# Slot ranking of the source-ordered edges done in two column ranges, with the source scatter gated per range

A Trainium2 kernel in raw Bass, reviewed for correctness before it was run.

## The reference

~~~python
import numpy as np
import jax
import jax.numpy as jnp
def _softmax(x, axis=-1):
    return jax.nn.softmax(x, axis=axis)
def _gelu(x):
    return jax.nn.gelu(x, approximate=True)
def _silu(x):
    return jax.nn.silu(x)
def _sigmoid(x):
    return jax.nn.sigmoid(x)
def _layernorm(x, axis=-1, eps=1e-05):
    m = jnp.mean(x, axis=axis, keepdims=True)
    v = jnp.var(x, axis=axis, keepdims=True)
    return (x - m) / jnp.sqrt(v + eps)
def _scatter_add(tgt, idx, src, axis=0):
    return tgt.at[idx].add(src)
def _segment_sum(src, seg, n):
    return jax.ops.segment_sum(src, seg, n)
kernel_name = 'mk_gnn_resnorm_d4_gnn_r16_85355c'
def setup_inputs(seed: int=0):
    np.random.seed(seed)
    _w = jnp.asarray
    def _rec_inputs():
        import jax
        import jax.numpy as jnp
        _gk = jax.random.key(seed)
        x = -0.0005121 + 1.001 * jax.random.normal(jax.random.fold_in(_gk, 1), (3125, 64), jnp.float32)
        _s = jax.random.randint(jax.random.fold_in(_gk, 2), (50000,), 0, 3125, jnp.int32)
        _d = jax.random.randint(jax.random.fold_in(_gk, 3), (50000,), 0, 3125, jnp.int32)
        _loop = jnp.arange(3125, dtype=jnp.int32)
        src = jnp.concatenate([_s, _d, _loop])
        dst = jnp.concatenate([_d, _s, _loop])
        _o = jnp.argsort(dst, stable=True)
        src = src[_o]
        dst = dst[_o]
        edge_attr_16 = 0.000196303 + 1.00016 * jax.random.normal(jax.random.fold_in(_gk, 11), (103125, 16), jnp.float32)
        edge_attr_64 = 1.36993e-05 + 0.999972 * jax.random.normal(jax.random.fold_in(_gk, 12), (103125, 64), jnp.float32)
        edge_attr_9 = 0.000739051 + 0.999958 * jax.random.normal(jax.random.fold_in(_gk, 13), (103125, 9), jnp.float32)
        return (x, src, dst, edge_attr_16, edge_attr_64, edge_attr_9)
    x, src, dst, edge_attr_16, edge_attr_64, edge_attr_9 = _rec_inputs()
    def _L0_gnn_setup():
        import jax, jax.numpy as jnp
        import numpy as np
        N = 3125
        E = 50000
        IN_NF = 64
        HID = 128
        OUT_NF = 64
        L = 4
        EH = HID // 2
        C = 1.0
        def _w(k, shape):
            return jax.random.normal(k, shape, dtype=jnp.float32) / np.sqrt(shape[-2]).astype(np.float32)
        key = jax.random.key(seed)
        ks = jax.random.split(key, 10)
        h = jax.random.normal(ks[0], (N, IN_NF), dtype=jnp.float32)
        edges = jax.random.randint(ks[1], (2, E), 0, N, dtype=jnp.int32)
        return {'h': h, 'edges': edges, 'W_in': _w(ks[2], (IN_NF, HID)), 'b_in': jnp.zeros((HID,), jnp.float32), 'eW1': _w(ks[3], (L, 2 * HID, EH)), 'eb1': jnp.zeros((L, EH), jnp.float32), 'eW2': _w(ks[4], (L, EH, EH)), 'eb2': jnp.zeros((L, EH), jnp.float32), 'nW1': _w(ks[5], (L, HID + EH, HID)), 'nb1': jnp.zeros((L, HID), jnp.float32), 'nW2': _w(ks[6], (L, HID, HID)), 'nb2': jnp.zeros((L, HID), jnp.float32), 'W_out': _w(ks[7], (HID, OUT_NF)), 'b_out': jnp.zeros((OUT_NF,), jnp.float32)}
    _L0_gnn_all = _L0_gnn_setup()
    _L0_gnn_in = {k: v for k, v in _L0_gnn_all.items() if k in ('W_in', 'b_in', 'eW1', 'eb1', 'eW2', 'eb2', 'nW1', 'nb1', 'nW2', 'nb2', 'W_out', 'b_out')}
    del _L0_gnn_all
    def _L1_gnn_setup():
        import jax, jax.numpy as jnp
        import numpy as np
        N, E = (625, 20000)
        D, S, HE = (64, 9, 64)
        H, DQK, DV = (8, 16, 16)
        OK, OV = (H * DQK, H * DV)
        EPS_BN = 1e-05
        def tensor_product(x_e, sh, w, C):
            acc = sh[:, 0:1] * (x_e @ C[:, 0, :])
            for s in range(1, S):
                acc = acc + sh[:, s:s + 1] * (x_e @ C[:, s, :])
            return acc * w
        def mlp2(x, w1, b1, w2, b2):
            return jax.nn.relu(x @ w1 + b1) @ w2 + b2
        key = jax.random.key(seed)
        ks = jax.random.split(key, 20)
        g = lambda k, shape, fan: jax.random.normal(k, shape, jnp.float32) / np.float32(np.sqrt(fan))
        return {'tfn_features': jax.random.normal(ks[0], (N, D), jnp.float32), 'edge_features': jax.random.normal(ks[1], (E, HE), jnp.float32), 'edge_sh': jax.random.normal(ks[2], (E, S), jnp.float32), 'Wq': g(ks[3], (D, OK), D), 'Cqk': g(ks[4], (D, S, OK), D * S), 'Cv': g(ks[5], (D, S, OV), D * S), 'k_w1': g(ks[6], (HE, HE), HE), 'k_b1': jnp.zeros((HE,), jnp.float32), 'k_w2': g(ks[7], (HE, OK), HE), 'k_b2': jnp.zeros((OK,), jnp.float32), 'v_w1': g(ks[8], (HE, HE), HE), 'v_b1': jnp.zeros((HE,), jnp.float32), 'v_w2': g(ks[9], (HE, OV), HE), 'v_b2': jnp.zeros((OV,), jnp.float32), 'W_out': g(ks[10], (OV, D), OV), 'W_self': g(ks[11], (D, D), D), 'gamma': jnp.ones((D,), jnp.float32), 'beta': jnp.zeros((D,), jnp.float32), 'edge_index': jax.random.randint(ks[12], (2, E), 0, N, dtype=jnp.int32)}
    _L1_gnn_all = _L1_gnn_setup()
    _L1_gnn_in = {k: v for k, v in _L1_gnn_all.items() if k in ('Wq', 'Cqk', 'Cv', 'k_w1', 'k_b1', 'k_w2', 'k_b2', 'v_w1', 'v_b1', 'v_w2', 'v_b2', 'W_out', 'W_self', 'gamma', 'beta')}
    del _L1_gnn_all
    def _L2_gnn_setup():
        import jax, jax.numpy as jnp
        import numpy as np
        N_NODES = 6250
        N_EDGES = 100000
        HIDDEN = 64
        EDGE_DIM = 16
        key = jax.random.key(seed)
        ks = jax.random.split(key, 9)
        x = jax.random.normal(ks[0], (N_NODES, HIDDEN), dtype=jnp.float32)
        edge_index = jax.random.randint(ks[1], (2, N_EDGES), 0, N_NODES, dtype=jnp.int32)
        edge_attr = jax.random.normal(ks[2], (N_EDGES, EDGE_DIM), dtype=jnp.float32)
        s1 = 1.0 / np.sqrt(HIDDEN * 2 + EDGE_DIM)
        s2 = 1.0 / np.sqrt(HIDDEN)
        s3 = 1.0 / np.sqrt(HIDDEN * 2)
        W1 = jax.random.uniform(ks[3], (HIDDEN * 2 + EDGE_DIM, HIDDEN), jnp.float32, -s1, s1)
        b1 = jax.random.uniform(ks[4], (HIDDEN,), jnp.float32, -s1, s1)
        W2 = jax.random.uniform(ks[5], (HIDDEN, HIDDEN), jnp.float32, -s2, s2)
        b2 = jax.random.uniform(ks[6], (HIDDEN,), jnp.float32, -s2, s2)
        W3 = jax.random.uniform(ks[7], (HIDDEN * 2, HIDDEN), jnp.float32, -s3, s3)
        b3 = jax.random.uniform(ks[8], (HIDDEN,), jnp.float32, -s3, s3)
        return {'x': x, 'edge_index': edge_index, 'edge_attr': edge_attr, 'W1': W1, 'b1': b1, 'W2': W2, 'b2': b2, 'W3': W3, 'b3': b3}
    _L2_gnn_all = _L2_gnn_setup()
    _L2_gnn_in = {k: v for k, v in _L2_gnn_all.items() if k in ('W1', 'b1', 'W2', 'b2', 'W3', 'b3')}
    del _L2_gnn_all
    def _L3_gnn_setup():
        import jax, jax.numpy as jnp
        import numpy as np
        N_NODES = 6250
        N_EDGES = 100000
        D_FEAT = 64
        key = jax.random.key(seed)
        k1, k2 = jax.random.split(key)
        x = jax.random.normal(k1, (N_NODES, D_FEAT), dtype=jnp.float32)
        edge_index = jax.random.randint(k2, (2, N_EDGES), 0, N_NODES, dtype=jnp.int64)
        return {'x': x, 'edge_index': edge_index}
    _L3_gnn_all = _L3_gnn_setup()
    _L3_gnn_in = {k: v for k, v in _L3_gnn_all.items() if k in ()}
    del _L3_gnn_all
    return {'x': x, 'src': src, 'dst': dst, 'edge_attr_16': edge_attr_16, 'edge_attr_64': edge_attr_64, 'edge_attr_9': edge_attr_9, 'L0_gnn_W_in': _L0_gnn_in['W_in'], 'L0_gnn_b_in': _L0_gnn_in['b_in'], 'L0_gnn_eW1': _L0_gnn_in['eW1'], 'L0_gnn_eb1': _L0_gnn_in['eb1'], 'L0_gnn_eW2': _L0_gnn_in['eW2'], 'L0_gnn_eb2': _L0_gnn_in['eb2'], 'L0_gnn_nW1': _L0_gnn_in['nW1'], 'L0_gnn_nb1': _L0_gnn_in['nb1'], 'L0_gnn_nW2': _L0_gnn_in['nW2'], 'L0_gnn_nb2': _L0_gnn_in['nb2'], 'L0_gnn_W_out': _L0_gnn_in['W_out'], 'L0_gnn_b_out': _L0_gnn_in['b_out'], 'L1_gnn_Wq': _L1_gnn_in['Wq'], 'L1_gnn_Cqk': _L1_gnn_in['Cqk'], 'L1_gnn_Cv': _L1_gnn_in['Cv'], 'L1_gnn_k_w1': _L1_gnn_in['k_w1'], 'L1_gnn_k_b1': _L1_gnn_in['k_b1'], 'L1_gnn_k_w2': _L1_gnn_in['k_w2'], 'L1_gnn_k_b2': _L1_gnn_in['k_b2'], 'L1_gnn_v_w1': _L1_gnn_in['v_w1'], 'L1_gnn_v_b1': _L1_gnn_in['v_b1'], 'L1_gnn_v_w2': _L1_gnn_in['v_w2'], 'L1_gnn_v_b2': _L1_gnn_in['v_b2'], 'L1_gnn_W_out': _L1_gnn_in['W_out'], 'L1_gnn_W_self': _L1_gnn_in['W_self'], 'L1_gnn_gamma': _L1_gnn_in['gamma'], 'L1_gnn_beta': _L1_gnn_in['beta'], 'L2_gnn_W1': _L2_gnn_in['W1'], 'L2_gnn_b1': _L2_gnn_in['b1'], 'L2_gnn_W2': _L2_gnn_in['W2'], 'L2_gnn_b2': _L2_gnn_in['b2'], 'L2_gnn_W3': _L2_gnn_in['W3'], 'L2_gnn_b3': _L2_gnn_in['b3']}
def reference(x, src, dst, edge_attr_16, edge_attr_64, edge_attr_9, L0_gnn_W_in, L0_gnn_b_in, L0_gnn_eW1, L0_gnn_eb1, L0_gnn_eW2, L0_gnn_eb2, L0_gnn_nW1, L0_gnn_nb1, L0_gnn_nW2, L0_gnn_nb2, L0_gnn_W_out, L0_gnn_b_out, L1_gnn_Wq, L1_gnn_Cqk, L1_gnn_Cv, L1_gnn_k_w1, L1_gnn_k_b1, L1_gnn_k_w2, L1_gnn_k_b2, L1_gnn_v_w1, L1_gnn_v_b1, L1_gnn_v_w2, L1_gnn_v_b2, L1_gnn_W_out, L1_gnn_W_self, L1_gnn_gamma, L1_gnn_beta, L2_gnn_W1, L2_gnn_b1, L2_gnn_W2, L2_gnn_b2, L2_gnn_W3, L2_gnn_b3):
    import jax
    import jax.numpy as jnp
    def _L0_gnn_ref(h, edges, W_in, b_in, eW1, eb1, eW2, eb2, nW1, nb1, nW2, nb2, W_out, b_out):
        import jax, jax.numpy as jnp
        import numpy as np
        N = 3125
        E = 50000
        IN_NF = 64
        HID = 128
        OUT_NF = 64
        L = 4
        EH = HID // 2
        C = 1.0
        def _w(k, shape):
            return jax.random.normal(k, shape, dtype=jnp.float32) / np.sqrt(shape[-2]).astype(np.float32)
        row, col = (edges[0], edges[1])
        h = h @ W_in + b_in
        def layer(hc, p):
            w1, b1, w2, b2, m1, c1, m2, c2 = p
            m = jnp.concatenate([hc[row], hc[col]], axis=1)
            m = jax.nn.silu(m @ w1 + b1)
            m = jax.nn.silu(m @ w2 + b2)
            agg = jax.ops.segment_sum(m, row, num_segments=N) * C
            z = jnp.concatenate([hc, agg], axis=1)
            z = jax.nn.silu(z @ m1 + c1)
            z = z @ m2 + c2
            return (hc + z, None)
        h, _ = jax.lax.scan(layer, h, (eW1, eb1, eW2, eb2, nW1, nb1, nW2, nb2))
        return h @ W_out + b_out
    def _L1_gnn_ref(tfn_features, edge_features, edge_sh, Wq, Cqk, Cv, k_w1, k_b1, k_w2, k_b2, v_w1, v_b1, v_w2, v_b2, W_out, W_self, gamma, beta, edge_index):
        import jax, jax.numpy as jnp
        import numpy as np
        N, E = (625, 20000)
        D, S, HE = (64, 9, 64)
        H, DQK, DV = (8, 16, 16)
        OK, OV = (H * DQK, H * DV)
        EPS_BN = 1e-05
        def tensor_product(x_e, sh, w, C):
            acc = sh[:, 0:1] * (x_e @ C[:, 0, :])
            for s in range(1, S):
                acc = acc + sh[:, s:s + 1] * (x_e @ C[:, s, :])
            return acc * w
        def mlp2(x, w1, b1, w2, b2):
            return jax.nn.relu(x @ w1 + b1) @ w2 + b2
        edge_dst, edge_src = (edge_index[0], edge_index[1])
        n = tfn_features.shape[0]
        q = (tfn_features @ Wq).reshape(n, H, DQK)
        x_dst = tfn_features[edge_dst]
        wk = mlp2(edge_features, k_w1, k_b1, k_w2, k_b2)
        wv = mlp2(edge_features, v_w1, v_b1, v_w2, v_b2)
        k = tensor_product(x_dst, edge_sh, wk, Cqk).reshape(-1, H, DQK)
        v = tensor_product(x_dst, edge_sh, wv, Cv).reshape(-1, H, DV)
        attn = jnp.einsum('ehd,ehd->eh', q[edge_src], k)
        amax = jax.ops.segment_max(attn, edge_src, num_segments=n)
        ex = jnp.exp(attn - amax[edge_src])
        denom = jax.ops.segment_sum(ex, edge_src, num_segments=n)
        alpha = ex / (denom[edge_src] + 1e-16)
        upd = jax.ops.segment_sum(v * alpha[..., None], edge_src, num_segments=n)
        upd = upd.reshape(n, OV) @ W_out
        out = tfn_features @ W_self + upd
        mu = out.mean(axis=0)
        var = out.var(axis=0)
        return (out - mu) * jax.lax.rsqrt(var + EPS_BN) * gamma + beta
    def _L2_gnn_ref(x, edge_index, edge_attr, W1, b1, W2, b2, W3, b3):
        import jax, jax.numpy as jnp
        import numpy as np
        N_NODES = 6250
        N_EDGES = 100000
        HIDDEN = 64
        EDGE_DIM = 16
        src, dst = (edge_index[0], edge_index[1])
        m_in = jnp.concatenate([x[src], x[dst], edge_attr], axis=-1)
        h = jax.nn.silu(m_in @ W1 + b1)
        messages = jax.nn.silu(h @ W2 + b2)
        agg = jax.ops.segment_sum(messages, dst, num_segments=x.shape[0])
        node_in = jnp.concatenate([x, agg], axis=-1)
        return jax.nn.silu(node_in @ W3 + b3)
    def _L3_gnn_ref(x, edge_index):
        import jax, jax.numpy as jnp
        import numpy as np
        N_NODES = 6250
        N_EDGES = 100000
        D_FEAT = 64
        from_, to_ = (edge_index[0], edge_index[1])
        n = x.shape[0]
        deg = jax.ops.segment_sum(jnp.ones_like(to_, dtype=x.dtype), to_, num_segments=n)
        deg_inv = jnp.where(deg > 0, 1.0 / jnp.sqrt(deg), 0.0)
        norm = deg_inv[from_] * deg_inv[to_]
        m_j = norm[:, None] * x[from_]
        out = jax.ops.segment_sum(m_j, to_, num_segments=n)
        return out
    edge_index = jnp.stack([src, dst])
    x = _layernorm(x + _L0_gnn_ref(x, edge_index, L0_gnn_W_in, L0_gnn_b_in, L0_gnn_eW1, L0_gnn_eb1, L0_gnn_eW2, L0_gnn_eb2, L0_gnn_nW1, L0_gnn_nb1, L0_gnn_nW2, L0_gnn_nb2, L0_gnn_W_out, L0_gnn_b_out), axis=-1)
    x = _layernorm(x + _L1_gnn_ref(x, edge_attr_64, edge_attr_9, L1_gnn_Wq, L1_gnn_Cqk, L1_gnn_Cv, L1_gnn_k_w1, L1_gnn_k_b1, L1_gnn_k_w2, L1_gnn_k_b2, L1_gnn_v_w1, L1_gnn_v_b1, L1_gnn_v_w2, L1_gnn_v_b2, L1_gnn_W_out, L1_gnn_W_self, L1_gnn_gamma, L1_gnn_beta, edge_index), axis=-1)
    x = _layernorm(x + _L2_gnn_ref(x, edge_index, edge_attr_16, L2_gnn_W1, L2_gnn_b1, L2_gnn_W2, L2_gnn_b2, L2_gnn_W3, L2_gnn_b3), axis=-1)
    x = _layernorm(x + _L3_gnn_ref(x, edge_index), axis=-1)
    return x
_drawn_inputs = setup_inputs
def setup_inputs(seed=0):
    import zlib
    import numpy as np
    out = dict(_drawn_inputs(seed))
    spreads = {'L0_gnn_b_in': (0.0, 0.1),
     'L0_gnn_eb1': (0.0, 0.1),
     'L0_gnn_eb2': (0.0, 0.1),
     'L0_gnn_nb1': (0.0, 0.499),
     'L0_gnn_nb2': (0.0, 0.368),
     'L0_gnn_b_out': (0.0, 0.8),
     'L1_gnn_k_b1': (0.0, 0.1),
     'L1_gnn_k_b2': (0.0, 0.1),
     'L1_gnn_v_b1': (0.0, 0.1),
     'L1_gnn_v_b2': (0.0, 0.1),
     'L1_gnn_gamma': (1.0, 0.2),
     'L1_gnn_beta': (0.0, 0.1)}
    factors = {}
    for name, (base, spread) in spreads.items():
        noise = np.random.default_rng([zlib.crc32(name.encode()), seed]).standard_normal(out[name].shape)
        drawn = base * np.exp(spread * noise) if base else spread * noise
        out[name] = jnp.asarray(drawn.astype(out[name].dtype))
    for name, factor in factors.items():
        out[name] = (out[name] * factor).astype(out[name].dtype)
    return out
~~~

## The kernel before

This version passed the check below.

Parts that the change does not touch are left out, as marked.

~~~python
from contextlib import ExitStack
import concourse.bass as bass
from concourse import mybir
ALU = mybir.AluOpType
ACT = mybir.ActivationFunctionType
AX = mybir.AxisListType
F32 = mybir.dt.float32
BF16 = mybir.dt.bfloat16
I32 = mybir.dt.int32
P = 128
N = 3125
NE = 103125
NB = -(-N // P)
NPAD = NB * P
W = 8
EC = -(-NE // P)
ETAIL = NE - (P - 1) * EC
SC = 13
WHOLE = ((0, P - 16), (P - 16, P - 1))
LEAD = 2
FC = 62
assert EC % SC == 0 and EC % FC == 0
def groups(per):
    return -(-((NE + NB * (per * P - 1)) // (per * P)) * per // W) * W // per
GT = 4
GE = GT * P
PER = {"s": 1, "d": 1}
TILES = {o: groups(PER[o]) * PER[o] for o in "sd"}
G = TILES["d"] // GT
D = 64
HID = 128
LAYERS = 4
AHEAD = 4
CH = 5
CHN = CH * P
HALF = CHN // 2
NCH = NB // CH
BIG = 1.0e30
NOKEY = 255
A, S = 16, 9
H, HD = 8, 16
OKV = 2 * H * HD
F_OTHER, F_KEY, F_SH, F_ATTR = 0, 1, 2, 2 + S
F_NODE = F_ATTR + A
FD = F_NODE + 1
WD = OKV + FD
CHUNK = -(-TILES["d"] // (2 * (LAYERS - 1) * GT)) * GT
KC = (S - 1) * D // P
XW = D + OKV
assert KC * P == (S - 1) * D
SQ = 4
DQ = P // SQ
assert D == 2 * DQ and KC * SQ == 2 * (S - 1)
AW = H * (HD + 1) + 1
EC8 = -(-EC // W) * W
KQ = 16
MQ = TILES["d"] // KQ
LQ = MQ * P
assert MQ * KQ == TILES["d"] and KQ * H == P
class Signal:
    def __init__(self, nc, ctx, name):
        self.sem = ctx.enter_context(nc.semaphore("s_" + name))
# ... lines 63 to 66 left out
class Turn:
# ... lines 68 to 73 left out
    def i(self, s):
        return self.t - s if self.fixed else self.t * self.u + (self.j - s)
    def buf(self, s, n=2):
        return (self.j - s) % n
    def uses(self, s, n=2):
        return (self.t - s) // n + 1 if self.fixed else self.t * (self.u // n) + (self.j - s) // n + 1
def turns(eng, n, depth, lead, body, unroll=2):
    total = n + depth
# ... lines 82 to 93 left out
def build(nc, x_in, src_in, dst_in, ea16, ea64, ea9, L0_W_in, L0_b_in, L0_eW1, L0_eb1, L0_eW2, L0_eb2, L0_nW1,
# ... lines 95 to 97 left out
    with ExitStack() as ctx:
# ... lines 99 to 103 left out
        def sb(name, shape, dt=F32):
            return ctx.enter_context(nc.sbuf_tensor(name, shape, dt))
        def dram(name, shape, dt=F32):
            return nc.dram_tensor(name, shape, dt, kind="Internal").ap()
        PS = ctx.enter_context(nc.psum_tensor("psum", [P, 8 * 512], F32))
# ... lines 109 to 122 left out
        def col(ap):
            return ap.rearrange("(p a) -> p a", a=1)
        def halves(lo):
            return PS[:, lo * 512:(lo + 2) * 512].rearrange("p (k n) -> p k n", k=2)[:, :, 0:HALF]
        ident = sb("ident", [P, P])
        lane = sb("lane", [P, 1])
        node_iota = sb("node_iota", [P, P])
        ones = sb("ones", [P, P])
        before = sb("before", [P, P])
# ... lines 132 to 141 left out
        def constants_pool():
            iota_done.at(pool.iota(node_iota[:], [[1, P]], base=0, channel_multiplier=0, allow_small_or_imprecise_dtypes=True))
            iota_done.at(pool.iota(lane[:], [[0, 1]], base=0, channel_multiplier=1, allow_small_or_imprecise_dtypes=True))
        def constants_dve():
            dve.memset(ones[:], 1.0)
            dve.memset(onesb[:], 1.0)
            dve.wait_ge(iota_done.sem, iota_done.n)
            step(dve.tensor_scalar(ident[:], node_iota[:], lane[:, 0:1], None, ALU.is_equal))
            patterns.at(dve.tensor_scalar(table[:, :, F_OTHER], table[:, :, F_OTHER], lane[:, 0:1], float(NB), ALU.add, ALU.mult))
            dve.tensor_scalar(before[:], node_iota[:], lane[:, 0:1], None, ALU.is_gt)
            dve.tensor_scalar(real[:], lane[:], float(N - (NB - 1) * P), None, ALU.is_lt)
            dve.tensor_copy(is_part[:], ident[0:3, 0:3])
        constants_pool()
        def split_work(name, n_, alloc):
            return (alloc(name + "_hi", [3, n_], BF16)[:], alloc(name + "_mid", [3, n_], BF16)[:],
                    alloc(name + "_low", [3, n_])[:], alloc(name + "_left", [3, n_])[:])
        def split_bias(row3, parts3, work):
            hi, mid, low, left = work
            step(dve.tensor_copy(hi, row3))
            step(dve.tensor_tensor(left, row3, hi, ALU.subtract))
            step(dve.tensor_copy(mid, left))
            step(dve.tensor_tensor(low, left, mid, ALU.subtract))
            step(dve.tensor_scalar(left, hi, is_part[:, 0:1], None, ALU.mult))
            step(dve.scalar_tensor_tensor(left, mid, is_part[:, 1:2], left, ALU.mult, ALU.add))
            step(dve.scalar_tensor_tensor(parts3, low, is_part[:, 2:3], left, ALU.mult, ALU.add))
        slots, keyrow, gidx, key, blk = {}, {}, {}, {}, {}
        for o in "sd":
            slots[o] = dram(f"slots_{o}", [TILES[o] * P, 2 if o == "s" else WD])
            keyrow[o] = dram(f"keyrow_{o}", [TILES[o] * P], BF16)
            gidx[o] = sb(f"gidx_{o}", [P, TILES[o]], I32)
            key[o] = sb(f"key_{o}", [P, TILES[o]])
            blk[o] = sb(f"blk_{o}", [1, -(-TILES[o] // (PER[o] * P)) * P], I32)
        xn = sb("xn", [P, NB, D])
        xT = sb("xT", [D, NPAD])
# ... lines 176 to 196 left out
        c1 = sb("c1", [HID, 1])
        m2 = sb("m2", [HID, HID])
        c2 = sb("c2", [HID, 1])
        pre = ctx.enter_context(ExitStack())
        def tmp(name, shape, dt=F32):
            return pre.enter_context(nc.sbuf_tensor(name, shape, dt))
        NG = EC // FC
        src = tmp("src", [P, EC], I32)
        dst = tmp("dst", [P, EC], I32)
        bucket8 = tmp("bucket", [P, EC8])
        bucket = bucket8[:, 0:EC]
        member = tmp("member", [P, EC])
        onesw8 = tmp("onesw", [P, EC8])
        onesw = onesw8[:, 0:EC]
        rank8 = tmp("rank", [P, EC8])
        rank = rank8[:, 0:EC]
        pos8 = tmp("pos", [P, EC8])
        pos = pos8[:, 0:EC]
        ibuf = tmp("ibuf", [P, EC], I32)
        row = {o: tmp(f"row_{o}", [P, EC], I32) for o in "sd"}
        rec_s = tmp("rec_s", [P, EC, 2])
        low_d = tmp("low_d", [P, EC], I32)
        pattern = tmp("pattern", [P, WD])
        tile_ends = tmp("tile_ends", [1, NB], I32)
        table = tmp("table", [P, TILES["s"], 2])
        rows_d = tmp("rows_d", [P, 4, FC, FD])
        sh_in = [tmp(f"sh_in{j}", [P, FC, S]) for j in range(2)]
        attr_in = [tmp(f"attr_in{j}", [P, FC, A]) for j in range(2)]
        cnt = tmp("cnt", [P, NB])
        first = tmp("first", [P, NB])
        itot = tmp("itot", [P, NB], I32)
        ngr = tmp("ngr", [P, NB])
        gend = tmp("gend", [P, NB])
        hit = tmp("hit", [P, 7, NB])
        gb = tmp("gb", [P, 7])
        gcol = tmp("gcol", [P, 7])
        keyt = tmp("keyt", [P, 8 * P], BF16)
        EW = 4
        kvw1 = tmp("kvw1", [D, 2 * D])
        kvb1 = tmp("kvb1", [P, 1])
        kvw2 = tmp("kvw2", [P, OKV])
        kvb2r = tmp("kvb2r", [3, OKV])
        kvb2 = tmp("kvb2", [3, OKV], BF16)
        kvb2w = split_work("kvb2w", OKV, tmp)
        hi8, lo8, node8, pos8 = bucket8, pos8, onesw8, rank8
        node_bc = [hT[:, j * W * P:(j + 1) * W * P] for j in range(2)]
        oh_loT = hT[:, 2 * W * P:3 * W * P]
        sorting = ctx.enter_context(ExitStack())
        def ts(name, shape, dt=F32):
            return sorting.enter_context(nc.sbuf_tensor(name, shape, dt))
        lot = ts("lot", [P, 7 * P], BF16)
        nodet = ts("nodet", [P, 7 * P])
        oh_lo = [ts(f"oh_lo{j}", [P, W, P], BF16) for j in range(2)]
        oh_hi = [ts(f"oh_hi{j}", [P, W, NB], BF16) for j in range(2)]
        lo_bc = [ts(f"lo_bc{j}", [P, W * P], BF16) for j in range(2)]
        snap = [ts(f"snap{j}", [P, (W + 1) * NB]) for j in range(2)]
        nodec = ts("nodec", [P, W])
        ties = [ts(f"ties{j}", [P, W]) for j in range(2)]
        tied = ts("tied", [P, W, P], BF16)
        iota_ps, earlier = bank[2][:, 0:P], bank[2][:, P:2 * P]
        chosen = ts("chosen", [P, W, NB])
# ... lines 258 to 262 left out
        def edges_dve():
            emptied.at(dve.memset(src[:], NB * P))
            emptied.at(dve.memset(dst[:], NB * P))
            dve.memset(onesw[:], 1.0)
            emptied.at(dve.memset(kvw2[:], 0.0))
            emptied.at(dve.memset(xn[:], 0.0))
            dve.memset(w2[:], 0.0)
            step(dve.memset(table[:], 0.0))
            patterns.at(dve.memset(table[:, :, F_KEY], float(NOKEY)))
        def edges_sp():
            sp.wait_ge(emptied.sem, 2)
# ... lines 274 to 306 left out
        dve.wait_ge(src_in_done.sem, src_in_done.n)
        totals, gb_done, gb_rows, rec_set, row_set = sig("totals"), sig("gb"), sig("gb_rows"), sig("rec_set"), sig("row_set")
        def count_dve(mine):
            step(dve.tensor_scalar(ibuf[:], mine[:], 7, None, ALU.logical_shift_right))
            step(dve.tensor_copy(bucket[:], ibuf[:]))
            for b in range(NB):
                step(dve.tensor_scalar(member[:], bucket[:], node_iota[:, b:b + 1], 0.0, ALU.is_equal, ALU.add, accum_out=cnt[:, b:b + 1]))
        def offsets_pe():
            pe.wait_ge(done.sem, done.n)
            pe.matmul(bank[4][:, 0:NB], ones[:], cnt[:], start=True, stop=True)
            totals.at(pe.matmul(bank[5][:, 0:NB], before[:], cnt[:], start=True, stop=True))
        def offsets_dve(o):
            size, GC = PER[o] * P, -(-TILES[o] // (PER[o] * P))
            dve.wait_ge(totals.sem, totals.n)
            step(dve.tensor_scalar(itot[:], bank[4][:, 0:NB], float(size - 1), None, ALU.add))
            step(dve.tensor_scalar(itot[:], itot[:], size.bit_length() - 1, None, ALU.logical_shift_right))
            step(dve.tensor_copy(ngr[:], itot[:]))
            step(dve.tensor_tensor_scan(gend[:], ones[:, 0:NB], ngr[:], 0.0, ALU.mult, ALU.add))
            step(dve.tensor_tensor(first[:], gend[:], ngr[:], ALU.subtract))
            step(dve.tensor_scalar(first[:], first[:], float(size), -1.0, ALU.mult, ALU.add))
            step(dve.tensor_tensor(first[:], first[:], bank[5][:, 0:NB], ALU.add))
            dve.wait_ge(iota_done.sem, iota_done.n)
            for h in range(GC):
                step(dve.tensor_scalar(hit[:, h, :], gend[:], gcol[:, h:h + 1], None, ALU.is_le))
            gb_done.at(dve.tensor_reduce(gb[:, 0:GC], hit[:, 0:GC, 0:NB - 1], AX.X, ALU.add))
        def blocks_pe(o):
            pe.wait_ge(gb_done.sem, gb_done.n)
            for h in range(-(-TILES[o] // (PER[o] * P))):
                ins = pe.matmul(PS[0:1, 6 * 512 + h * P:6 * 512 + (h + 1) * P], gb[:, h:h + 1], ident[:], start=True, stop=True)
            gb_rows.at(ins)
        places_ready, placed = [], sig("placed")
        ranked = [rank, pos]
        def ranks_s_dve():
            for b in range(NB):
                r = ranked[b % 2]
                step(dve.tensor_scalar(member[:], bucket[:], node_iota[:, b:b + 1], None, ALU.is_equal))
                if b >= 2:
                    dve.wait_ge(placed.sem, placed.n + b - 1)
                step(dve.tensor_tensor_scan(r[:], onesw[:], member[:], first[:, b:b + 1], ALU.mult, ALU.add))
                step(dve.tensor_tensor(r[:], r[:], member[:], ALU.mult))
                places_ready.append(done.n)
        def ranks_s_pe():
            for b in range(NB):
                pe.wait_ge(done.sem, places_ready[b])
                pe.nop(nofuse=True)
                for lo, hi in ((0, 512), (512, EC)):
                    ins = pe.matmul(PS[:, lo:hi], ident[:], ranked[b % 2][:, lo:hi], start=b == 0, stop=b == NB - 1)
                placed.at(ins)
            dve.wait_ge(placed.sem, placed.n)
        def rows_of_dve(o, at):
            n = TILES[o]
            GC = -(-n // (PER[o] * P))
            step(dve.tensor_copy(ibuf[:], at))
            step(dve.tensor_scalar(row[o][:], ibuf[:], P - 1, None, ALU.bitwise_and))
            step(dve.tensor_scalar(ibuf[:], ibuf[:], 7, None, ALU.logical_shift_right))
            step(dve.scalar_tensor_tensor(rank[:], row[o][:], float(n), ibuf[:], ALU.mult, ALU.add))
            step(dve.tensor_scalar(member[:], bucket[:], float(NB), float(2 * n * P), ALU.is_ge, ALU.mult))
            row_set.at(dve.tensor_tensor(row[o][:], rank[:], member[:], ALU.add))
            dve.wait_ge(gb_rows.sem, gb_rows.n)
            step(dve.tensor_copy(blk[o][:], PS[0:1, 6 * 512:6 * 512 + GC * P]))
        def pattern_d_dve():
            step(dve.memset(pattern[:], 0.0))
            patterns.at(dve.memset(pattern[:, OKV + F_KEY:OKV + F_KEY + 1], float(NOKEY)))
            patterns.at(dve.tensor_scalar(pattern[:, OKV + F_OTHER:OKV + F_OTHER + 1], lane[:, 0:1], float(NB), None, ALU.mult))
            patterns.at(dve.memset(pattern[:, OKV + F_NODE:OKV + F_NODE + 1], -1.0))
        def records_s_dve():
            step(dve.tensor_scalar(ibuf[:], src[:], P - 1, None, ALU.bitwise_and))
            rec_set.at(dve.tensor_copy(rec_s[:, :, F_KEY], ibuf[:]))
            dve.wait_ge(rec_set.sem, rec_set.n)
        def others_s_dve():
            dve.wait_ge(dst_in_done.sem, dst_in_done.n)
            rec_set.at(dve.tensor_copy(rec_s[:, :, F_OTHER], dst[:]))
        def pattern_d_sp():
            sp.wait_ge(patterns.sem, patterns.n)
            sp.nop(nofuse=True)
            filled_d.at(sp.dma_start(wide_rows[:, EC:TILES["d"], :], pattern[:].unsqueeze(1).broadcast_to([P, TILES["d"] - EC, WD])), 16)
        def ends_dve():
            step(dve.tensor_scalar(tile_ends[:], gend[0:1, :], -1.0, 0.0, ALU.add, ALU.max))
        def ends_sp(at):
            sp.wait_ge(done.sem, at)
            sp.wait_ge(filled_d.sem, filled_d.n)
            sp.nop(nofuse=True)
            for b in range(0, NB, CH):
                last = nc.values_load_multi_w_load_instructions(
                    tile_ends[0:1, b:b + CH], engines=[sp.engine], min_val=0, max_val=TILES["d"] - 1,
                    skip_runtime_bounds_check_because="a block's last tile lies before the end of the table")[1]
                for t_ in last:
                    filled_d.at(sp.dma_start(wide_rows[:, bass.ds(t_, 1), :], pattern[:].unsqueeze(1)), 16)
        records_s_dve()
        count_dve(src)
        offsets_pe()
        offsets_dve("s")
        blocks_pe("s")
        others_s_dve()
        ranks_s_dve()
        ranks_s_pe()
        rows_of_dve("s", PS[:, 0:EC])
        rows_s_set = row_set.n
        pattern_d_dve()
        pattern_d_sp()
        dve.wait_ge(weights_in.sem, weights_in.n)
        split_bias(kvb2r[:], kvb2[:], kvb2w)
        biases_split = done.n
        NT8 = EC8 // W
        digits, counted, prefixed, snapped = sig("oh_set"), sig("summed"), sig("pre_done"), sig("silu1")
        turned_lo, gathered, rows_kept = sig("oht_set"), sig("local_done"), sig("keys_copied")
        rows_turned, rows_out = sig("keys_turned"), sig("keys_out")
        lo_in = [sig(f"keys_in{j}") for j in range(2)]
        node_in = [sig(f"feat_in{j}") for j in range(2)]
        def digits_of(k, s_):
            i, j = k.i(s_), k.buf(s_)
            dve.tensor_tensor(oh_hi[j][:], iota_ps[:, 0:NB].unsqueeze(1).broadcast_to([P, W, NB]),
                              hi8[:, bass.ds(i * W, W)].unsqueeze(2).broadcast_to([P, W, NB]), ALU.is_equal)
            dve.tensor_tensor(oh_lo[j][:], iota_ps.unsqueeze(1).broadcast_to([P, W, P]),
                              lo8[:, bass.ds(i * W, W)].unsqueeze(2).broadcast_to([P, W, P]), ALU.is_equal).then_inc(digits.sem, 1)
        def columns_dve():
            step(dve.tensor_scalar(low_d[:], dst[:], P - 1, None, ALU.bitwise_and))
            dve.memset(lo8[:, EC:EC8], 0.0)
            dve.memset(hi8[:, EC:EC8], float(NB))
            dve.memset(node8[:, EC:EC8], float(NPAD))
            dve.tensor_copy(iota_ps, node_iota[:])
            dve.tensor_scalar(earlier, node_iota[:], lane[:, 0:1], None, ALU.is_lt)
            step(dve.memset(oh_lo[0][:], 0.0))
            step(dve.tensor_scalar(ibuf[:], dst[:], 7, None, ALU.logical_shift_right))
            dve.tensor_copy(hi8[:, 0:EC], ibuf[:])
            dve.tensor_copy(lo8[:, 0:EC], low_d[:])
            step(dve.tensor_copy(node8[:, 0:EC], dst[:]))
        def rows_pe():
            pe.wait_ge(done.sem, done.n)
            pe.nop(nofuse=True)
            for lo, of in ((4, lo8), (6, node8)):
                for h in range(0, EC8, P):
                    w = min(P, EC8 - h)
                    ins = pe.transpose(PS[0:w, lo * 512 + h:lo * 512 + h + P], of[:, h:h + w], ident[:])
                rows_turned.at(ins)
        def rows_dve():
            dve.wait_ge(rows_turned.sem, rows_turned.n)
            w = EC8 // P * P
            for lo, to in ((4, lot), (6, nodet)):
                rows_kept.at(dve.tensor_copy(to[:, 0:w], PS[:, lo * 512:lo * 512 + w]))
                rows_kept.at(dve.tensor_copy(to[0:EC8 - w, w:w + P], PS[0:EC8 - w, lo * 512 + w:lo * 512 + w + P]))
        def rows_sp():
            sp.wait_ge(rows_kept.sem, rows_kept.n)
# ... lines 450 to 480 left out
        def first_dve():
            dve.wait_ge(gb_rows.sem, gb_rows.n)
            GC = -(-TILES["d"] // (PER["d"] * P))
            step(dve.tensor_copy(blk["d"][:], PS[0:1, 6 * 512:6 * 512 + GC * P]))
            step(dve.tensor_scalar(snap[1][:, W * NB:(W + 1) * NB], first[:], 1.0, None, ALU.add))
        def places_sp():
            def turn(k):
# ... lines 488 to 498 left out
        def places_pe():
            pe.wait_ge(done.sem, done.n)
            def turn(k):
# ... lines 502 to 511 left out
                if k.live(1):
# ... lines 513 to 516 left out
                    pe.nop(nofuse=True)
                    pe.matmul(bank[4][:, 0:(W + 1) * NB], ident[:], snap[1 - j][:, W * NB:(W + 1) * NB].unsqueeze(1).broadcast_to([P, W + 1, NB]),
                              start=True, stop=True, skip_group_check=True)
                    for t in range(W):
# ... lines 521 to 533 left out
        def places_dve():
            def turn(k):
# ... lines 536 to 550 left out
                if k.live(1):
                    i, j = k.i(1), k.buf(1)
                    dve.wait_ge(lo_in[j].sem, lo_in[j].n + k.uses(1) * 16)
                    if k.has(1, 1):
                        dve.wait_ge(gathered.sem, gathered.n + i)
                    dve.tensor_scalar(oh_loT[:], lo_bc[j][:], lane[:, 0:1], None, ALU.is_equal).then_inc(turned_lo.sem, 1)
                    if k.has(1, 1):
                        dve.wait_ge(tie_set.sem, tie_set.n + i)
# ... lines 559 to 561 left out
                    for t in range(W):
                        ins = dve.scalar_tensor_tensor(tied[:, t, :], node_bc[j][:, t * P:(t + 1) * P], nodec[:, t:t + 1], earlier,
                                                       ALU.is_equal, ALU.mult, accum_out=ties[j][:, t:t + 1])
                    ins.then_inc(tie_set.sem, 1)
            turns(dve, NT8, 2, 5, turn)
# ... lines 567 to 594 left out
        step(dve.tensor_copy(ibuf[:], pos8[:, 0:EC]))
        step(dve.tensor_scalar(row["d"][:], ibuf[:], P - 1, None, ALU.bitwise_and))
        step(dve.tensor_scalar(ibuf[:], ibuf[:], 7, None, ALU.logical_shift_right))
        step(dve.scalar_tensor_tensor(rank[:], row["d"][:], float(TILES["d"]), ibuf[:], ALU.mult, ALU.add))
        step(dve.tensor_scalar(member[:], hi8[:, 0:EC], float(NB), float(2 * TILES["d"] * P), ALU.is_ge, ALU.mult))
        row_set.at(dve.tensor_tensor(row["d"][:], rank[:], member[:], ALU.add))
        ends_sp(ends_set)
        sorting.close()
# ... lines 603 to 608 left out
        def transpose_nodes(src_t, dst_t):
            def nodes_pe():
                for i in range(NCH):
# ... lines 612 to 614 left out
                    for b in range(CH):
                        at = i % 2 * 1024 + b * P
                        ins = pe.transpose(PS[0:D, at:at + P], src_t[:, i * CH + b, :], ident[:])
                    ins.then_inc(turned.sem, 1)
            def nodes_act():
# ... lines 620 to 725 left out
                    ins = pe.matmul(bank[k][:, 0:HALF], w_in[:], xT[:, i * CHN + k * HALF:i * CHN + (k + 1) * HALF], start=True, stop=True)
                ins.then_inc(product.sem, 1)
        def h_act():
            for i in range(NCH):
                act.wait_ge(product.sem, product.n + i + 1)
                act.activation(hT[:, i * CHN:(i + 1) * CHN].rearrange("p (k n) -> p k n", k=2), halves(0), ACT.Identity,
                               bias=b_in[:, 0:1]).then_inc(evicted.sem, 1)
        h_pe()
        h_act()
        product.n += NCH
        evicted.n += NCH
        meet()
        first_products()
        nf = -(-EC // EW)
        namesf = ("e_turned", "e_turnT", "e_first", "e_relu", "e_second", "e_out")
        e_turned, e_turnT, e_first, e_relu, e_second, e_out = (sig(x) for x in namesf)
        e_loaded = [sig(f"e_loaded{j}") for j in range(AHEAD)]
        loads = [len(WHOLE) + (min(i * EW, EC - EW) < ETAIL) for i in range(nf)]
        def first_column(i):
            return min(i * EW, EC - EW)
        scattered = [sig(f"scattered{j}") for j in range(2)]
        feats_in = [sig(f"feats_in{j}") for j in range(2)]
        fields_set = sig("fields_set")
        rec_in = sig("rec_in")
        e_gone = [sig(f"e_gone{j}") for j in range(AHEAD)]
        def group_dmas(g):
            return 2 * len(WHOLE) + (2 if ETAIL > g * FC else 0)
        def scatter_s_pool():
            pool.wait_ge(filled_s.sem, filled_s.n)
            pool.wait_ge(rec_set.sem, rec_set.n)
            pool.wait_ge(row_set.sem, rows_s_set)
            pool.nop(nofuse=True)
            for c in range(EC):
                j = c // SC % 2
                if c % SC == 0 and c >= 2 * SC:
                    pool.wait_ge(scattered[j].sem, scattered[j].n)
                    pool.nop(nofuse=True)
                if c >= 2 * LEAD and c % LEAD == 0:
                    pool.wait_ge(described.sem, described.n - LEAD)
                    pool.nop(nofuse=True)
                scattered[j].at(pool.indirect_dma_start(
                    slots["s"], bass.IndirectOffsetOnAxis(ap=row["s"][:, c:c + 1], axis=0), rec_s[:, c, :], None,
                    bounds_check=TILES["s"] * P - 1, oob_is_err=False, engine_sem=described.sem), 16)
                described.n += 1
        def scatter_d_pool():
            pool.wait_ge(filled_d.sem, filled_d.n)
            pool.wait_ge(row_set.sem, row_set.n)
            pool.nop(nofuse=True)
            for i in range(nf):
                j, c0 = i % AHEAD, first_column(i)
                pool.wait_ge(e_out.sem, i + 1)
                pool.wait_ge(rec_in.sem, i + 1)
                pool.nop(nofuse=True)
                for t in range(i * EW - c0, EW):
                    e_gone[j].at(pool.indirect_dma_start(
                        slots["d"], bass.IndirectOffsetOnAxis(ap=row["d"][:, c0 + t:c0 + t + 1], axis=0),
                        eo[j][:, t, :], None, bounds_check=TILES["d"] * P - 1, oob_is_err=False), 16)
        def rows_gone(eng, i):
            eng.wait_ge(e_gone[i % AHEAD].sem, 16 * EW * (i // AHEAD + 1))
        def records_dve(i):
            j, c0 = i % AHEAD, first_column(i)
            if i >= AHEAD:
                rows_gone(dve, i - AHEAD)
            ring = c0 % (4 * FC)
            rec_in.at(dve.tensor_copy(eo[j][:, :, OKV:WD], rows_d[:].rearrange("p j c r -> p (j c) r")[:, ring:ring + EW, :]))
# ... lines 791 to 794 left out
        def fields_dve(g):
            j, cols = g % 4, slice(g * FC, (g + 1) * FC)
            fields_set.at(dve.tensor_copy(rows_d[:, j, :, F_OTHER], src[:, cols]))
            fields_set.at(dve.tensor_copy(rows_d[:, j, :, F_KEY], low_d[:, cols]))
            fields_set.at(dve.tensor_copy(rows_d[:, j, :, F_NODE], dst[:, cols]))
            dve.wait_ge(feats_in[g % 2].sem, sum(16 * group_dmas(h) for h in range(g % 2, g + 1, 2)))
            fields_set.at(dve.tensor_copy(rows_d[:, j, :, F_SH:F_SH + S], sh_in[g % 2][:]))
            fields_set.at(dve.tensor_copy(rows_d[:, j, :, F_ATTR:F_ATTR + A], attr_in[g % 2][:]))
        def features_sp(g):
            j, c0 = g % 2, g * FC
            if g >= 2:
                sp.wait_ge(fields_set.sem, 5 * (g - 1))
                sp.nop(nofuse=True)
            tail = min(ETAIL - c0, FC)
            for to, in_ in ((sh_in[j], ea9), (attr_in[j], ea16)):
                for p0, p1 in WHOLE:
# ... lines 811 to 827 left out
        def keys_pe(o, at):
# ... lines 829 to 831 left out
            for h in range(n // P):
                pe.transpose(PS[:, 4 * 512 + h * P:4 * 512 + (h + 1) * P], key[o][:, h * P:(h + 1) * P], ident[:])
            w = n // P * P
            keys_turned.at(pe.transpose(PS[0:n - w, 4 * 512 + w:4 * 512 + w + P], key[o][:, w:n], ident[:]))
        def keys_dve(o, to):
            n = TILES[o]
# ... lines 838 to 851 left out
        def factor_pe():
            pe.wait_ge(done.sem, biases_split)
            pe.wait_ge(weights_in.sem, weights_in.n)
            def turn(k):
                if k.t == keys_at:
                    keys_pe("s", table_kept)
                if k.live(5):
                    i, j = k.i(5), k.buf(5)
                    lo = 2 + 4 * j
                    pe.wait_ge(e_relu.sem, e_relu.n + i + 1)
                    if k.has(5, 2):
                        pe.wait_ge(e_out.sem, e_out.n + i - 1)
                    for h in range(2):
                        pe.matmul(bank[lo + h][:, :], onesb[:], kvb2[:].unsqueeze(1).broadcast_to([3, 2, OKV]), start=True, stop=True)
                    for t in range(EW):
                        ins = pe.matmul(PS[:, lo * 512 + t * OKV:lo * 512 + (t + 1) * OKV], ehid[j][:, t * P:(t + 1) * P], kvw2[:],
                                        start=False, stop=True, skip_group_check=True)
                    ins.then_inc(e_second.sem, 1)
# ... lines 870 to 875 left out
                if k.live(3):
# ... lines 877 to 881 left out
                    for t in range(EW):
                        ins = pe.transpose(bank[0][0:D, t * P:(t + 1) * P], ein[j][:, t * D:(t + 1) * D], ident[:])
                    ins.then_inc(e_turned.sem, 1)
            turns(pe, nf, 5, nf + 5, turn, AHEAD)
        def factor_act():
            act.wait_ge(weights_in.sem, weights_in.n)
            act.wait_ge(row_set.sem, row_set.n)
            act.nop(nofuse=True)
            def turn(k):
                if k.live(0):
# ... lines 892 to 896 left out
                    for p0, p1 in WHOLE:
                        act.dma_start(ein[j][p0:p1, :], ea64[p0 * EC:p1 * EC, :].rearrange("(p c) f -> p c f", c=EC)[:, c0:c0 + EW, :].rearrange(
                            "p c f -> p (c f)")).then_inc(e_loaded[j].sem, 16)
                    tail = min(ETAIL - c0, EW)
                    if tail > 0:
                        act.dma_start(ein[j][P - 1:P, 0:tail * D], ea64[(P - 1) * EC + c0:(P - 1) * EC + c0 + tail, :].rearrange(
                            "(a c) f -> a (c f)", a=1)).then_inc(e_loaded[j].sem, 16)
                if k.live(5):
                    i, j = k.i(5), k.buf(5, AHEAD)
                    lo = 2 + 4 * k.buf(5)
                    act.wait_ge(e_second.sem, e_second.n + i + 1)
                    if k.has(5, AHEAD):
                        rows_gone(act, i - AHEAD)
                    act.copy(eo[j][:, :, 0:OKV], PS[:, lo * 512:lo * 512 + EW * OKV].rearrange("p (t f) -> p t f", f=OKV)).then_inc(e_out.sem, 1)
                if k.live(4):
                    i, j = k.i(4), k.buf(4)
# ... lines 913 to 956 left out
        def net_buffers(of):
            stack = ctx.enter_context(ExitStack())
            def nb(name, shape, dt=F32):
                return stack.enter_context(nc.sbuf_tensor(f"{name}_{of}", shape, dt))
# ... lines 961 to 965 left out
        chunk = [chunks.enter_context(nc.sbuf_tensor(f"chunk{j}", [P, CHUNK, FD], F32)) for j in range(2)]
        turnedc = [chunks.enter_context(nc.sbuf_tensor(f"turnedc{j}", [GT * FD, CHUNK // GT * P], F32)) for j in range(2)]
        qst_b = chunks.enter_context(nc.sbuf_tensor("qst_b", [P, CH, D], F32))
        def edge_messages(o, local, feature=None, opening={}):
# ... lines 970 to 1084 left out
            def messages_dve():
                def turn(k):
# ... lines 1087 to 1091 left out
                    if k.live(3):
                        i, j = k.i(3), k.buf(3)
                        dve.wait_ge(keys_in[j].sem, keys_in[j].n + k.uses(3) * 16)
                        if k.has(3, 1):
                            dve.wait_ge(local_done.sem, local_done.n + i)
                        dve.tensor_scalar(oht[:], kr[j][:], lane[:, 0:1], None, ALU.is_equal).then_inc(oht_set.sem, 1)
                    if k.live(5):
                        i, j = k.i(5), k.buf(5)
                        if k.has(5, 2):
                            dve.wait_ge(summed.sem, summed.n + i - 1)
                        dve.tensor_tensor(
                            ohs[j][:], node_iota[:].unsqueeze(1).broadcast_to([P, W, P]),
                            key[o][:, bass.ds(i * W, W)].unsqueeze(2).broadcast_to([P, W, P]), ALU.is_equal).then_inc(oh_set.sem, 1)
                    if k.live(6):
                        i, j = k.i(6), k.buf(6)
# ... lines 1107 to 1382 left out
        def t1(name, shape, dt=F32):
            return ctx1.enter_context(nc.sbuf_tensor(name, shape, dt))
# ... lines 1385 to 1444 left out
        yst = [lasts.enter_context(nc.sbuf_tensor(f"yst{j}", [P, 2, OKV], F32)) for j in range(2)]
        NY = -(-NB // 2)
# ... lines 1447 to 1473 left out
        def y_dve():
            for m in range(NY):
                j, n_ = m % 2, of_step(m)
                dve.wait_ge(y_formed.sem, y_formed.n + m + 1)
                if m >= 2:
                    dve.wait_ge(y_out[j].sem, y_out[j].n + 16 * (m // 2))
                dve.tensor_copy(yst[j][:, 0:n_, :], bank[4 + j][:, 0:n_ * OKV].rearrange("p (b f) -> p b f", f=OKV)).then_inc(y_kept.sem, 1)
        def y_sp():
            for m in range(NY):
                j, n_ = m % 2, of_step(m)
                sp.wait_ge(y_kept.sem, y_kept.n + m + 1)
                sp.nop(nofuse=True)
                sp.dma_start(xr2[2 * m * P:(2 * m + n_) * P, D:XW].rearrange("(b p) f -> p b f", p=P), yst[j][:, 0:n_, :]).then_inc(y_out[j].sem, 16)
            for j in range(2):
                sp.wait_ge(y_out[j].sem, y_out[j].n + 16 * len(range(j, NY, 2)))
# ... lines 1489 to 1502 left out
        def t2(name, shape, dt=F32):
            return loop1.enter_context(nc.sbuf_tensor(name, shape, dt))
# ... lines 1505 to 1621 left out
        def logits_dve():
# ... lines 1623 to 1648 left out
            def turn(k):
# ... lines 1650 to 1666 left out
                if k.live(2):
                    j = k.buf(2)
                    dve.wait_ge(keys_in1[j].sem, keys_in1[j].n + k.uses(2) * 16)
                    upto(dve, "q_here", k, 2, 2)
                    dve.tensor_scalar(oht1[j], kr[j][:, 0:GE], lane[:, 0:1], None, ALU.is_equal).then_inc(s1["oht1_set"].sem, 1)
                if k.live(3):
                    i, j = k.i(3), k.buf(3)
# ... lines 1674 to 1702 left out
        def t4(name, shape, dt=F32):
            return loop3.enter_context(nc.sbuf_tensor(name, shape, dt))
# ... lines 1705 to 1820 left out
        def t3(name, shape, dt=F32):
            return loop2.enter_context(nc.sbuf_tensor(name, shape, dt))
# ... lines 1823 to 1880 left out
        def sums_dve():
            def turn(k):
                if k.live(1):
                    i, j = k.i(1), k.buf(1)
                    upto(dve, "summed1", k, 1, 2)
                    dve.tensor_tensor(
                        ohs2[j][:], node_iota[:].unsqueeze(1).broadcast_to([P, W, P]),
                        key["d"][:, bass.ds(i * W, W)].unsqueeze(2).broadcast_to([P, W, P]), ALU.is_equal).then_inc(s1["oh1_set"].sem, 1)
                if k.live(3):
                    i, j = k.i(3), k.buf(3)
# ... lines 1891 to 2100 left out
        def conv_dve():
            def turn(k):
# ... lines 2103 to 2107 left out
                if k.live(3):
# ... lines 2109 to 2111 left out
                    dve.tensor_tensor(
                        ohs[b][:], node_iota[:].unsqueeze(1).broadcast_to([P, W, P]),
                        key["d"][:, bass.ds(i * W, W)].unsqueeze(2).broadcast_to([P, W, P]), ALU.is_equal).then_inc(oh_set.sem, 1)
                if k.live(4):
                    i, j = k.i(4), k.buf(4)
# ... lines 2117 to 2147 left out
IN = ["x", "src", "dst", "edge_attr_16", "edge_attr_64", "edge_attr_9",
# ... lines 2149 to 2153 left out
def kernel(**inputs):
# ... lines 2155 to 2159 left out
    for name in IN:
        a = np.ascontiguousarray(inputs[name])
        arrays["in_" + name] = a
        args.append(nc.dram_tensor("in_" + name, a.shape, mybir.dt.from_np(a.dtype), kind="ExternalInput").ap())
    args.append(nc.dram_tensor("out_0", (N, D), F32, kind="ExternalOutput").ap())
# ... lines 2165 to 2168 left out
~~~

## The change

The source-side ranking gives every edge its slot row before the Pool engine scatters the records into `slots["s"]`. This version ranks the first `FIRST` = 104 columns on their own and publishes their rows. It then ranks the remaining 702 columns from counts saved in `reached`. The Pool scatter can start on the first range while VectorE and TensorE are still working on the second, and it waits again only at column `FIRST`.

~~~diff
--- before.py
+++ after.py
@@ -16,8 +16,9 @@
 EC = -(-NE // P)
 ETAIL = NE - (P - 1) * EC
 SC = 13
 WHOLE = ((0, P - 16), (P - 16, P - 1))
+FIRST = 8 * SC
 LEAD = 2
 FC = 62
 assert EC % SC == 0 and EC % FC == 0
 def groups(per):
@@ -223,8 +224,9 @@
         sh_in = [tmp(f"sh_in{j}", [P, FC, S]) for j in range(2)]
         attr_in = [tmp(f"attr_in{j}", [P, FC, A]) for j in range(2)]
         cnt = tmp("cnt", [P, NB])
         first = tmp("first", [P, NB])
+        reached = tmp("reached", [P, NB])
         itot = tmp("itot", [P, NB], I32)
         ngr = tmp("ngr", [P, NB])
         gend = tmp("gend", [P, NB])
         hit = tmp("hit", [P, 7, NB])
@@ -335,36 +337,44 @@
                 ins = pe.matmul(PS[0:1, 6 * 512 + h * P:6 * 512 + (h + 1) * P], gb[:, h:h + 1], ident[:], start=True, stop=True)
             gb_rows.at(ins)
         places_ready, placed = [], sig("placed")
         ranked = [rank, pos]
-        def ranks_s_dve():
+        early, rest = slice(0, FIRST), slice(FIRST, EC)
+        early_ps, rest_ps = bank[3][:, 0:FIRST], PS[:, 0:EC - FIRST]
+        def ranks_s_dve(cols):
+            places_ready.clear()
             for b in range(NB):
                 r = ranked[b % 2]
-                step(dve.tensor_scalar(member[:], bucket[:], node_iota[:, b:b + 1], None, ALU.is_equal))
+                step(dve.tensor_scalar(member[:, cols], bucket[:, cols], node_iota[:, b:b + 1], None, ALU.is_equal))
                 if b >= 2:
                     dve.wait_ge(placed.sem, placed.n + b - 1)
-                step(dve.tensor_tensor_scan(r[:], onesw[:], member[:], first[:, b:b + 1], ALU.mult, ALU.add))
-                step(dve.tensor_tensor(r[:], r[:], member[:], ALU.mult))
+                before_these = first if cols == early else reached
+                step(dve.tensor_tensor_scan(r[:, cols], onesw[:, cols], member[:, cols], before_these[:, b:b + 1], ALU.mult, ALU.add))
+                if cols == early:
+                    step(dve.tensor_copy(reached[:, b:b + 1], r[:, FIRST - 1:FIRST]))
+                step(dve.tensor_tensor(r[:, cols], r[:, cols], member[:, cols], ALU.mult))
                 places_ready.append(done.n)
-        def ranks_s_pe():
+        def ranks_s_pe(cols, at):
+            n_ = cols.stop - cols.start
             for b in range(NB):
                 pe.wait_ge(done.sem, places_ready[b])
                 pe.nop(nofuse=True)
-                for lo, hi in ((0, 512), (512, EC)):
-                    ins = pe.matmul(PS[:, lo:hi], ident[:], ranked[b % 2][:, lo:hi], start=b == 0, stop=b == NB - 1)
+                for lo in range(0, n_, 512):
+                    hi = min(lo + 512, n_)
+                    ins = pe.matmul(at[:, lo:hi], ident[:], ranked[b % 2][:, cols.start + lo:cols.start + hi], start=b == 0, stop=b == NB - 1)
                 placed.at(ins)
             dve.wait_ge(placed.sem, placed.n)
-        def rows_of_dve(o, at):
-            n = TILES[o]
-            GC = -(-n // (PER[o] * P))
-            step(dve.tensor_copy(ibuf[:], at))
-            step(dve.tensor_scalar(row[o][:], ibuf[:], P - 1, None, ALU.bitwise_and))
-            step(dve.tensor_scalar(ibuf[:], ibuf[:], 7, None, ALU.logical_shift_right))
-            step(dve.scalar_tensor_tensor(rank[:], row[o][:], float(n), ibuf[:], ALU.mult, ALU.add))
-            step(dve.tensor_scalar(member[:], bucket[:], float(NB), float(2 * n * P), ALU.is_ge, ALU.mult))
-            row_set.at(dve.tensor_tensor(row[o][:], rank[:], member[:], ALU.add))
+        def rows_s_dve(at, cols):
+            n = TILES["s"]
+            step(dve.tensor_copy(ibuf[:, cols], at))
+            step(dve.tensor_scalar(row["s"][:, cols], ibuf[:, cols], P - 1, None, ALU.bitwise_and))
+            step(dve.tensor_scalar(ibuf[:, cols], ibuf[:, cols], 7, None, ALU.logical_shift_right))
+            step(dve.scalar_tensor_tensor(rank[:, cols], row["s"][:, cols], float(n), ibuf[:, cols], ALU.mult, ALU.add))
+            step(dve.tensor_scalar(member[:, cols], bucket[:, cols], float(NB), float(2 * n * P), ALU.is_ge, ALU.mult))
+            row_set.at(dve.tensor_tensor(row["s"][:, cols], rank[:, cols], member[:, cols], ALU.add))
+        def blocks_s_dve():
             dve.wait_ge(gb_rows.sem, gb_rows.n)
-            step(dve.tensor_copy(blk[o][:], PS[0:1, 6 * 512:6 * 512 + GC * P]))
+            step(dve.tensor_copy(blk["s"][:], PS[0:1, 6 * 512:6 * 512 + -(-TILES["s"] // (PER["s"] * P)) * P]))
         def pattern_d_dve():
             step(dve.memset(pattern[:], 0.0))
             patterns.at(dve.memset(pattern[:, OKV + F_KEY:OKV + F_KEY + 1], float(NOKEY)))
             patterns.at(dve.tensor_scalar(pattern[:, OKV + F_OTHER:OKV + F_OTHER + 1], lane[:, 0:1], float(NB), None, ALU.mult))
@@ -397,12 +407,17 @@
         offsets_pe()
         offsets_dve("s")
         blocks_pe("s")
         others_s_dve()
-        ranks_s_dve()
-        ranks_s_pe()
-        rows_of_dve("s", PS[:, 0:EC])
+        ranks_s_dve(early)
+        ranks_s_pe(early, early_ps)
+        rows_s_dve(early_ps, early)
+        early_set = row_set.n
+        ranks_s_dve(rest)
+        ranks_s_pe(rest, rest_ps)
+        rows_s_dve(rest_ps, rest)
         rows_s_set = row_set.n
+        blocks_s_dve()
         pattern_d_dve()
         pattern_d_sp()
         dve.wait_ge(weights_in.sem, weights_in.n)
         split_bias(kvb2r[:], kvb2[:], kvb2w)
@@ -752,12 +767,15 @@
             return 2 * len(WHOLE) + (2 if ETAIL > g * FC else 0)
         def scatter_s_pool():
             pool.wait_ge(filled_s.sem, filled_s.n)
             pool.wait_ge(rec_set.sem, rec_set.n)
-            pool.wait_ge(row_set.sem, rows_s_set)
+            pool.wait_ge(row_set.sem, early_set)
             pool.nop(nofuse=True)
             for c in range(EC):
                 j = c // SC % 2
+                if c == FIRST:
+                    pool.wait_ge(row_set.sem, rows_s_set)
+                    pool.nop(nofuse=True)
                 if c % SC == 0 and c >= 2 * SC:
                     pool.wait_ge(scattered[j].sem, scattered[j].n)
                     pool.nop(nofuse=True)
                 if c >= 2 * LEAD and c % LEAD == 0:
~~~

## The check

The check is the build for the chip, then a run in the instruction-level simulator with its race detector on. The run must end, and the outputs must be finite and agree with the reference within bounds. The ways it can end:

A. it passes
B. a data race: two accesses to the same memory (SBUF, PSUM or DRAM) that nothing orders, a PSUM bank conflict among them
C. a semaphore race: a wait that different increments can meet, or an increment or clear that is not ordered with a wait and can change what the wait sees
D. deadlock or hang: instructions wait on each other for ever, whether the build finds the cycle, the simulator stops, or the run times out
E. NaN or inf turns up in an output or on the way
F. wrong values: finite, but they differ from the reference by more than the check allows
G. a read of memory that was never written or still holds another tile's data, or an access out of bounds
H. the build refuses the kernel: no space, an operand or instruction that the hardware rules do not allow, or a check of the builder such as low-precision accumulation
I. the chip stops the program with an error

## The review, before the run

**Sizes.** EC is 806, so the ranges are 0:104 and 104:806. FIRST = 8·SC and is even, so the gate at `c == FIRST` falls on a boundary of both the SC and the LEAD pacing. That pacing is unchanged.

**Rank continuity.** The scan starts from `first[:, b]` and yields first plus the inclusive count. `reached[:, b]` copies `r[:, FIRST - 1:FIRST]` before the masking multiply overwrites `r`, and each instruction is a `step`. The rest scan starts from `reached`, so its values equal those of one 806-column scan. `cols == early` compares slices by value, so the branch is right. `cnt` still covers all columns, and `first` is not changed between the passes.

**`rank`/`pos` double buffer.** VectorE writes `r`, and TensorE reads it after `places_ready[b]`.
- In the early pass `placed.n` is 0 while the waits are built, so trip b waits for b-1, meaning matmuls 0..b-2 are done.
- `ranks_s_pe` then raises `placed.n` to 25 and VectorE waits for 25.
- In the rest pass trip b waits for 25+b-1. For b=2 that is 26, which is the first rest matmul, the last reader of the same buffer.
- The final wait is 50.
- `places_ready.clear()` only affects Python, because the early waits were already emitted.

**PSUM.** Early results use `bank[3][:, 0:104]`. Rest uses `PS[:, 0:702]`, cut at 512, so each matmul stays in one bank (512 and 190 columns). Right-hand columns are offset by `cols.start`. Every group starts at b=0 and covers all 128 partitions, so no stale element is read.

VectorE copies `early_ps` in a `step` after all 25 early matmuls. TensorE's next write waits on a later `done` value, so no engine meets another in a bank there. Later TensorE users of bank 3 follow that wait. The visible neighbours use banks 2, 4, 5 and 6–7.

**Scratch in `rows_s_dve`.** The early call uses `rank`, `member`, `ibuf` and `row["s"]` only in columns 0:104, after TensorE has finished reading. The rest pass touches only 104:806. The last early instruction increments `row_set` without a VectorE wait. The next instructions are on disjoint columns, and later `step`s follow it in VectorE's queue. The two calls cover all of `row["s"]`. Padding edges (bucket 25) still get `2 * n * P` and are dropped by the bounds check.

**Scatter gate.** `row_set` becomes 1 after early and 2 after rest. Pool waits for `early_set` = 1, then `rows_s_set` = 2 before column 104. Below 104 it reads `row["s"][:, c:c + 1]`, while VectorE writes only columns from 104 up. `rec_s` is complete before ranking starts and is guarded by `rec_set`; the table fill is guarded by `filled_s`. Later waits take `row_set.n` after the destination rows are added (3), so they stay full waits. Increments come only from VectorE in program order.

**Deadlock.** The ranking waits on nothing from Pool. The scatter needs less at its start than before and the same at column 104.

**Block table.** `blocks_s_dve` keeps the `gb_rows` wait and still precedes the destination-side reuse of banks 6–7. 832 tiles give 7·128 values, as before.

**Build.** `reached` adds 100 bytes per partition. A rough sum of the visible buffers leaves room, but hidden allocations prevent an exact total. Slices are unit-step fp32 or int32 and remain aligned. No semaphore is added.

**Least trust.** The new use of bank 3 deserves the least, since earlier users in omitted lines cannot be read. At this point the counting, offset and block-table matmuls are visible, and they use other banks. SBUF headroom is second.

Chances: A 89%, B 4%, C 1%, D 1%, E 0.5%, F 1.5%, G 1%, H 1.5%, I 0.5%.

Forecast: A

## The result

The version passed the check. It also gave the right result on a Trainium2 chip.

## An earlier try

An earlier version of this change failed with a data race:

~~~text
RaceCondition: Single-core race (core 0)
WRITE(rank) without proper synchronization with prior op READ(rank) which is DVE instruction #63, but this WRITE is only synchronized with DVE instructions through #62.
Prior Instruction I-205 : DVE TensorCopy wait:S[s_dve_step]>=46 out=[dt.float32@reached_set:[[25, 128], [1, 1]]] in=[dt.float32@rank_set+103:[[808, 128], [1, 1]]] 
Current Instruction I-206 : DVE TensorTensor out=[dt.float32@rank_set:[[808, 128], [1, 104]]] in=[dt.float32@rank_set:[[808, 128], [1, 104]], dt.float32@member_set:[[806, 128], [1, 104]]] op=AluOpType.mult  update:S[s_dve_step]++1
~~~

From that version to this one:

~~~diff
--- before.py
+++ after.py
@@ -344,19 +344,19 @@
             places_ready.clear()
             for b in range(NB):
                 r = ranked[b % 2]
                 step(dve.tensor_scalar(member[:, cols], bucket[:, cols], node_iota[:, b:b + 1], None, ALU.is_equal))
                 if b >= 2:
                     dve.wait_ge(placed.sem, placed.n + b - 1)
                 before_these = first if cols == early else reached
                 step(dve.tensor_tensor_scan(r[:, cols], onesw[:, cols], member[:, cols], before_these[:, b:b + 1], ALU.mult, ALU.add))
                 if cols == early:
-                    dve.tensor_copy(reached[:, b:b + 1], r[:, FIRST - 1:FIRST])
+                    step(dve.tensor_copy(reached[:, b:b + 1], r[:, FIRST - 1:FIRST]))
                 step(dve.tensor_tensor(r[:, cols], r[:, cols], member[:, cols], ALU.mult))
                 places_ready.append(done.n)
         def ranks_s_pe(cols, at):
             n_ = cols.stop - cols.start
             for b in range(NB):
                 pe.wait_ge(done.sem, places_ready[b])
                 pe.nop(nofuse=True)
                 for lo in range(0, n_, 512):
                     hi = min(lo + 512, n_)
~~~

## Which parts matter

Each of these was run through the same check:

- the change without its part at lines 756 to 760 (from `pool.wait_ge(row_set.sem, rows_s_set)`) of the kernel before: passed the check

## Why

**The saved count.** The rest pass is right only if `reached[:, b]` holds the scan's value at column 103 (`first` plus the inclusive count), before masking. The early pass orders this as scan, copy, multiply:
- `step(dve.tensor_tensor_scan(r[:, cols], ...))`
- `step(dve.tensor_copy(reached[:, b:b + 1], r[:, FIRST - 1:FIRST]))`
- `step(dve.tensor_tensor(r[:, cols], r[:, cols], member[:, cols], ALU.mult))`

The multiply writes `r` in place over columns 0 to 103, so it overwrites the element the copy reads. The `step` around the copy makes the multiply wait for it.

The earlier try had the copy without `step` and failed there. Its report names the read `rank_set+103`, which is column `FIRST - 1`, and the write `[1, 104]` on `rank_set`. The copy's output carries no offset into `reached_set`, so this is column 0, trip b = 0. The copy waited for `s_dve_step` at 46. The multiply carried no wait and was covered only through instruction #62, while the copy was #63. Wrapping that one line is the only difference to the version that passed.

Whether the unwrapped form would give wrong numbers on a chip was not run. The evidence is the race detector's report alone.

**The two rank buffers.** `ranked` alternates `rank` and `pos`, and VectorE waits with `dve.wait_ge(placed.sem, placed.n + b - 1)` from trip 2 on.
- In the early pass `placed.n` is 0, so trip 2 waits for 1, the matmul of trip 0.
- `ranks_s_pe` then adds 25 increments, and its final wait is for 25.
- In the rest pass trip 2 waits for 26, the last matmul of rest trip 0, which read the same buffer.

Building both passes' VectorE waits before TensorE's increments were counted would have made the rest waits 25 too low (not run).

**The handover to TensorE.** `places_ready.clear()` empties a Python list after the early waits have been emitted. Without it, rest trips would index the early entries, and TensorE could read `r` before VectorE wrote the rest columns (not run).

**PSUM.** The early sums use `bank[3][:, 0:FIRST]`. The rest sums use `PS[:, 0:702]`, cut at 512 counted from the start of the range, so the matmuls have 512 and 190 columns and neither crosses a bank. A cut at absolute column 512 would have given a piece from 408 to 702, across the boundary (not run). The PSUM page of the Trainium skill limits one matmul output to one bank.

**The scatter.** `row_set` is 1 after the early rows and 2 after the rest. Pool starts at `early_set` and waits again at `if c == FIRST:` for `rows_s_set`. Below column 104 it reads index columns that VectorE no longer writes. Without the second wait, nothing printed in `scatter_s_pool` would order its later reads after VectorE's writes (not run). The function is defined after a call of `meet()`, whose body is left out; if that call already holds Pool behind VectorE's ranking, the order would come from there.

The run without the scatter hunk puts Pool back on one wait for `rows_s_set`. It passed, so the split ranking passes the check by itself and the early start is not needed for correctness. That run does not test the second wait, because it also takes away the earlier first wait that the second one completes.

**Not settled.** No timing is shown, and the call of `scatter_s_pool` and the body of `meet()` are left out, so whether the scatter really overlaps the rest ranking is open. The bodies of `Signal` and `step`, and any earlier use of bank 3, lie in lines left out; for those only the pass and the chip result speak.

## On a chip

The version gave the right result on a Trainium2 chip, but the result shown does not say how often it ran or how the engines were timed, and it gives no figure for the gain from the earlier scatter. The VectorE page of the Trainium skill says that the drain between VectorE instructions does not make a same-engine read-after-write safe. The pair that the earlier try left unordered is a read followed by a write, which that statement does not cover. In the code, the dependent instructions of the ranking pass are separated by `step`; no chip run is shown for the form without it.

## The review in hindsight

The forecast of A was right. The step that decided it was under "Rank continuity": "`reached[:, b]` copies `r[:, FIRST - 1:FIRST]` before the masking multiply overwrites `r`, and each instruction is a `step`." That names both the overlap at column 103 and the thing that orders it. The earlier try failed at exactly that point when the copy lacked its `step`.

The counts of `placed` and `row_set` also hold, and they close the buffer reuse and the scatter gate.

Two flaws are small. The review put the least trust in bank 3 and gave the copy one sentence, although that copy is a new read wedged between two instructions on the same buffer and was the place where a slip really broke the check. It also calls placed value 26 "the first rest matmul". A rest trip issues two matmuls and `placed.at(ins)` sits on the second, so 26 marks the last matmul of rest trip 0. The conclusion is unchanged.

## What to carry to other kernels

When a change inserts a read between a producer and an in-place update of the same buffer, check that the update waits for the inserted read, even if all three run on one engine. A wait on the producer does not cover the new reader: the earlier try failed with a race on a single overlapping column. When a pass is split in two, recount every semaphore wait from the value the first half leaves behind. A run that removes both an early start and its later gate shows that the rest passes the check without them, but not that the gate is needed.
